# A change to a kernel

A Trainium2 kernel in raw Bass. Each change is traced through the code before it is run; then its result is given, and at the end why.

## The inputs

From the reference program:

~~~python
kernel_name = 'mk_macaron_d1_jaxref_r4_d1dc18'
~~~

The reference program's inputs, by name, type and shape:

~~~text
L0_attn_x: float32 [16, 512, 256]
L0_attn_Wq: float32 [256, 256]
L0_attn_bq: float32 [256]
L0_attn_Wk: float32 [256, 256]
L0_attn_bk: float32 [256]
L0_attn_Wv: float32 [256, 256]
L0_attn_bv: float32 [256]
L0_attn_Wo: float32 [256, 256]
L0_attn_bo: float32 [256]
L0_ffn_sim_matrix: float32 [256, 16]
L0_ffn_gates: float32 [16]
L0_ffn_q_proj: float32 [16, 256, 64]
L0_ffn_k_proj: float32 [16, 256, 64]
L0_ffn_v_proj: float32 [16, 256, 64]
L0_ffn_o_proj: float32 [16, 64, 256]
~~~

## The kernel

This version passes the check below. Parts that the changes do not touch are left out, as marked.

~~~python
from contextlib import ExitStack
import concourse.bass as bass
from concourse import mybir
F32 = mybir.dt.float32
ALU = mybir.AluOpType
ACT = mybir.ActivationFunctionType
ds = bass.ds
P = 128
NB, T, D = 16, 512, 256
KC = D // P
TPB = T // P
TILES = NB * TPB
H, HD = 16, D // 16
HG = 4
GROUPS = H // HG
STEPS = NB * GROUPS
UNITS = HG * TPB
E, ED = 16, 64
QKV = 3 * ED
TOPK = 31
ROUNDS = (TOPK + 7) // 8
LAST = TOPK - 8 * (ROUNDS - 1) - 1
SLOTS = 16
RING = 8
TOP_LAG, EXP_LAG, OUT_LAG, CTX_LAG = 3, 4, 5, 6
LAG_B = 5
LAG_A = 5
RINGX = 12
CHUNKS = E // 2
CTXW = HG * (HD + 1)
BIG = 3.0e38
MASKED = -1.0e30
START = {"a": 3, "b": 0}
BANK = {
    "ctxT": (-1, 2), "x": (0, 1), "hT": (2, 1), "lg": (2, 2),
    "ch0": (6, 2), "ch1": (7, 1), "ch2": (7, 2), "ch3": (8, 1), "ch4": (8, 2), "ch5": (9, 1), "ch6": (9, 2),
    "ch7": (10, 1), "qkT": (11, 1), "sc": (11, 2), "pT": (15, 1), "pv": (15, 2), "mixT0": (16, 1),
    "mixT1": (16, 2), "y": (17, 1), "xn": (18, 2),
}
ONLY_A, ONLY_B = ("ctxT", "x"), ("xn",)
def fill(job, key, t, last=False):
    keys = [k for k in BANK if k not in (ONLY_B if job == "a" else ONLY_A)]
    def time(k):
        return 2 * BANK[k][0] + BANK[k][1]
    own = keys.index(key)
    after = 0 if last else sum(time(k) + 2 * SLOTS < time(key) for k in keys)
    still = 0 if isinstance(t, int) and t == 0 else sum(time(k) - 2 * SLOTS > time(key) for k in keys)
    return t * len(keys) + (own + after - still)
def fills(job):
    return TILES * (len(BANK) - len(ONLY_B if job == "a" else ONLY_A))
def build(nc, x, wqk, bqk, wv, bv, wo, bo, sim, gates, wf, wof, out):
    with ExitStack() as ctx:
        def sb(name, *shape):
            return ctx.enter_context(nc.sbuf_tensor(name, list(shape), F32))
        def bank(name):
            return ctx.enter_context(nc.psum_tensor(name, [P, 512], F32))
        def sem(name):
            return ctx.enter_context(nc.semaphore(name))
        ident = sb("ident", P, P)
# ... lines 60 to 62 left out
        minus_one = sb("minus_one", P, E)
# ... lines 64 to 80 left out
        QT = sb("QT", P, T)
        KT = sb("KT", P, T)
        VT = sb("VT", HG * HD, T)
        V1 = sb("V1", P, TPB, HG, 2 * HD)
        cT = sb("cT", P, P)
        S = sb("S", P, RING, T)
        W = sb("W", P, 2, T)
        M8 = sb("M8", P, RING, 8 * ROUNDS)
        NM = sb("NM", P, RING, 1)
        MK = sb("MK", P, T)
        EX = sb("EX", P, 2, T)
        PR = sb("PR", P, 4, T)
        PTs = sb("PTs", P, 2, T)
        ctxr = sb("ctxr", P, 2, GROUPS, TPB * CTXW)
        x1r = sb("x1r", P, RINGX * D)
        crec = sb("crec", P, GROUPS, HG)
        ctxn = sb("ctxn", P, GROUPS, HG, HD)
        ctxT = sb("ctxT", P, KC, P)
# ... lines 99 to 146 left out
        jobs = {n: Job(n) for n in "ab"}
        for n, J in jobs.items():
# ... lines 149 to 164 left out
        xn = sb("xn", P, D)
        pS = [bank("pS0"), bank("pS1")]
        pT = [bank("pT0"), bank("pT1")]
        pO = bank("pO")
        pG = bank("pG")
# ... lines 170 to 182 left out
        s_kp, s_ke = sem("s_kp"), sem("s_ke")
        s_vt, s_vte = sem("s_vt"), sem("s_vte")
        s_vp, s_ve = sem("s_vp"), sem("s_ve")
        s_sc = sem("s_sc")
        s_ev = sem("s_ev")
        s_tk = sem("s_tk")
        s_nm = sem("s_nm")
        s_ex = sem("s_ex")
        s_ge = sem("s_ge")
        s_pr = sem("s_pr")
        s_prd = sem("s_prd")
        s_pt = sem("s_pt")
        s_pe = sem("s_pe")
        s_pv = sem("s_pv")
        s_oc = sem("s_oc")
        s_ot = sem("s_ot")
        s_o = sem("s_o")
        PASSES = 2 * ROUNDS - 1
        TH = 8 * (ROUNDS - 1) + LAST
        block = ctx.enter_context(nc.Block())
        def wait(eng, s, v):
            if not isinstance(v, int) or v > 0:
                eng.wait_ge(s, v)
        def held(eng, *counts):
            for s, v in counts:
                wait(eng, s, v)
            eng.sem_inc(s_passed[eng.engine], 1)
        def emit(eng, step):
            none = (None, None)
            step(eng, None, False, False, none, (0, None), None)
            with eng.Fori(1, LAG_B - 1) as t:
                step(eng, None, False, False, none, (t, t - 1), None)
            step(eng, None, False, False, none, (LAG_B - 1, LAG_B - 2), 0)
            step(eng, 0, True, False, none, (LAG_B, LAG_B - 1), 1)
            with eng.Fori(1, LAG_A) as s:
                step(eng, s, True, True, none, (s + LAG_B, s + LAG_B - 1), s + 1)
            s = LAG_A
            step(eng, s, True, True, (0, None), (s + LAG_B, s + LAG_B - 1), s + 1)
            with eng.Fori(LAG_A + 1, STEPS - LAG_B) as s:
                step(eng, s, True, True, (s - LAG_A, s - LAG_A - 1), (s + LAG_B, s + LAG_B - 1), s + 1)
            s = STEPS - LAG_B
            step(eng, s, True, True, (s - LAG_A, s - LAG_A - 1), (None, TILES - 1), s + 1)
            with eng.Fori(STEPS - LAG_B + 1, STEPS) as s:
                step(eng, s, True, True, (s - LAG_A, s - LAG_A - 1), none, s + 1)
            step(eng, STEPS, False, True, (STEPS - LAG_A, STEPS - LAG_A - 1), none, None)
            with eng.Fori(STEPS + 1 - LAG_A, TILES) as t:
                step(eng, None, False, False, (t, t - 1), none, None)
            step(eng, None, False, False, (None, TILES - 1), none, None)
        def both(a, b, j):
            out = []
            for n, (t, before) in (("a", a), ("b", b)):
                if before is not None:
                    out.append((jobs[n], before, j - START[n] + SLOTS, t is None))
                if t is not None:
                    out.append((jobs[n], t, j - START[n], False))
            return out
        def masked(eng, s, l):
            if l < 0:
                s, l = s - 1, l + UNITS
            if isinstance(s, int) and s < 0:
                return
            if l % HG == HG - 1:
                wait(eng, s_prd, s * TPB + (l // HG + 1))
            else:
                wait(eng, s_pr, s * (UNITS - TPB) + (l // HG * (HG - 1) + l % HG + 1))
        def lagged(s, j, lag, attn, prev):
            if (j >= lag and not attn) or (j < lag and not prev):
                return None
            return s * UNITS + (j - lag)
        x_t = x.rearrange("b (n p) d -> (b n) p d", p=P)
        out_t = out.rearrange("b (n p) d -> (b n) p d", p=P)
        LOADS = 6
        @block.sync
        def _(sp):
# ... lines 257 to 263 left out
            def step(sp, s, attn, prev, a, b, nx):
                if nx is not None:
                    wait(sp, s_ke, nx)
                    wait(sp, s_vte, nx)
                    sp.dma_start(wqk_cur[:], wqk[ds(nx % GROUPS, 1)].rearrange("a p c m -> p (a c) m")
                                 ).then_inc(s_w, 16)
                    sp.dma_start(wv_cur[:], wv[ds(nx % GROUPS, 1)].rearrange("a p c m -> p (a c) m")
                                 ).then_inc(s_w, 16)
                    sp.dma_start(bv_cur[:], bv[ds(nx % GROUPS, 1)].rearrange("a p c -> p (a c)")
                                 ).then_inc(s_w, 16)
                    sp.dma_start(bqk_cur[:], bqk[ds(nx % GROUPS, 1)].rearrange("a p c -> p (a c)")
                                 ).then_inc(s_w, 16)
                    wait(sp, s_vt, nx)
                    nb = nx // GROUPS
                    last = isinstance(s, int) and s >= STEPS - LAG_B or (
                        s is not None and not isinstance(s, int) and s.min_val >= STEPS - LAG_B)
                    sp.wait_ge(jobs["b"].sem["read"],
                               fills("b") if last else fill("b", "xn", nb * TPB + TPB - 1) + 1)
                    sp.dma_start(xnT[:], xnT_all[:, ds((nb % 2) * KC * T, KC * T)]
                                 .rearrange("p (c t) -> p c t", c=KC)).then_inc(s_xc, 16)
                t, before = b
                if t is not None:
                    J = jobs["b"]
                    if before is not None:
                        sp.wait_ge(J.sem["full"], fill("b", "y", before) + 1)
                    sp.dma_start(J.x[:, ds((t + 1) % 2 * D, D)], x_t[ds((t + 1) % TILES, 1)]
                                 .rearrange("a p d -> (a p) d")).then_inc(J.sem["x_in"], 16)
                t, before = a
                if before is not None:
                    J = jobs["a"]
                    sp.wait_ge(J.sem["read"], fill("a", "y", before, t is None) + 1)
                    sp.dma_start(out_t[ds(before, 1)].rearrange("a p d -> (a p) d"), y[:]
                                 ).then_inc(J.sem["out_st"], 16)
# ... lines 297 to 300 left out
        def _(pe):
# ... lines 302 to 313 left out
            def x_add(F, two, src, t, ring):
                return nc.tensor.matmul(F[:, 0:D], (ident2 if two else ident)[:], src[:, ds((t % ring) * D, D)],
                                        start=False, stop=True)
            def ffn(J, t, r, part, last):
                q = J.sem
                F = J.F
# ... lines 320 to 386 left out
            def step(pe, s, attn, prev, a, b, nx):
                for j in range(SLOTS):
                    qt, hh = divmod(j, HG)
                    if attn:
                        u = s * UNITS + j
                        if j == 0:
                            pe.wait_ge(s_ke, s + 1)
                        wait(pe, s_ev, u - 1)
                        r0 = 32 * hh
                        nc.tensor.matmul(pS[j % 2][:], QT[r0:r0 + HD, qt * P:(qt + 1) * P], KT[r0:r0 + HD, :],
# ... lines 397 to 400 left out
                    if u is not None:
                        lj = (j - OUT_LAG) % SLOTS
                        masked(pe, s, j - OUT_LAG)
                        wait(pe, s_pe, u - 1)
                        for c in range(TPB):
                            mm = nc.tensor.transpose(pT[lj % 2][:, c * P:(c + 1) * P],
                                                     PR[:, lj % 4, c * P:(c + 1) * P], ident[:])
                        mm.then_inc(s_pt, 1)
                    if lagged(s, j, CTX_LAG, attn, prev) is not None and (j - CTX_LAG) % HG == HG - 1:
                        lq = (j - CTX_LAG) % SLOTS // HG
                        n = (s if j >= CTX_LAG else s - 1) * TPB + lq
                        pe.wait_ge(s_oc, n + 1)
                        wait(pe, s_o, n)
                        if lq == 2:
                            pe.wait_ge(s_ke, s + 1)
                        elif attn:
                            pe.wait_ge(s_ve, s + 1)
                        nc.tensor.transpose(pG[:, 0:P], cT[:], ident[:]).then_inc(s_ot, 1)
                    for J, t, r, last in both(a, b, j):
                        ffn(J, t, r, 2, last)
                    if attn and j == 4:
                        held(pe, (s_vte, s + 1))
                        w = HG * HD
                        for n in range(TPB):
                            mm = nc.tensor.transpose(pG[:, n * w:(n + 1) * w], VT[:, n * P:(n + 1) * P],
                                                     ident[0:w, 0:w])
                        mm.then_inc(s_vp, 1)
                    if u is not None:
                        lq, lh = divmod(lj, HG)
                        if lj == 0:
                            pe.wait_ge(s_ve, s + 1)
                        if lh == 0:
                            wait(pe, s_oc, (s if j >= OUT_LAG else s - 1) * TPB + lq)
                        pe.wait_ge(s_pe, u + 1)
                        for c in range(TPB):
                            mm = nc.tensor.matmul(pO[32 * lh:32 * lh + 32, 0:P], V1[:, c, lh, :],
                                                  PTs[:, lj % 2, c * P:(c + 1) * P],
                                                  start=c == 0, stop=c == TPB - 1)
                        mm.then_inc(s_pv, 1)
                    if attn and j == 3:
                        pe.wait_ge(s_ke, s + 1)
                        wait(pe, s_o, s * TPB - 1)
                        for c in range(KC):
                            mm = nc.tensor.matmul(pG[0:HG * HD, :], wv_cur[:, c, :], xnT[:, c, :],
                                                  start=c == 0, stop=c == KC - 1)
                        mm.then_inc(s_vt, 1)
                    if nx is not None and j == 14:
                        pe.wait_ge(s_w, 64 * (nx + 1))
                        pe.wait_ge(s_xc, 16 * (nx + 1))
                        if attn:
                            pe.wait_ge(s_o, s * TPB + 2)
                        for c in range(KC):
                            mm = nc.tensor.matmul(pG[:, :], wqk_cur[:, c, :], xnT[:, c, :], start=c == 0,
                                                  stop=c == KC - 1)
# ... lines 455 to 463 left out
        def _(act):
# ... lines 465 to 468 left out
            def ffn(J, t, r, part, last):
                q = J.sem
                F = J.F
                x_now = J.x[:, ds((t % 2) * D, D)]
                if J.n == "b" and (r, part) == (0, 1):
                    held(act, (q["x_in"], (t + 1) * 16))
                    nc.scalar.activation(J.junk[:], x_now, ACT.Copy, accum_out=J.sm[:]).then_inc(q["x_sum"], 1)
                if (r, part) == (0, 2):
                    held(act, (q["x_mean"], t + 1))
                    nc.scalar.activation(J.junk[:], x_now, ACT.Square, bias=J.mn[:], accum_out=J.vs[:]
                                         ).then_inc(q["x_sq"], 1)
                if (r, part) == (1, 2):
                    held(act, (q["x_bias"], t + 1))
                    nc.scalar.activation(J.h[:], x_now, ACT.Identity, scale=J.rstd[:], bias=J.nmr[:]
                                         ).then_inc(q["h_norm"], 1)
                    act.wait_ge(q["h_norm"], t + 1)
                    nc.scalar.activation(J.junk[:], J.h[:], ACT.Square, accum_out=J.ss[:]).then_inc(q["h_sq"], 1)
                if (r, part) == (5, 2):
                    act.wait_ge(q["gate"], 7 * t + 7)
                    nc.scalar.activation(J.eg[:], J.RL[:], ACT.Exp, bias=J.nv[:]).then_inc(q["gate_exp"], 1)
                if (r, part) == (6, 1):
                    act.wait_ge(q["gate_em"], t + 1)
                    nc.scalar.activation(J.junk[:, 0:E], J.em[:], ACT.Copy, accum_out=J.gs[:]
                                         ).then_inc(q["gate_sum"], 1)
                if (r, part) == (14, 2):
                    act.wait_ge(q["sc_nmax"], t + 1)
                    nc.scalar.activation(J.Pf[:], J.Sr[:], ACT.Exp, bias=J.nm[:], scale=ED ** -0.5,
                                         accum_out=J.rs[:]).then_inc(q["sc_exp"], 1)
                if J.n == "b" and (r, part) == (17, 2):
                    held(act, (q["y_mean"], t + 1))
                    nc.scalar.activation(J.junk[:], x1r[:, ds((t % RINGX) * D, D)], ACT.Square, bias=mny[:],
                                         accum_out=vsy[:]).then_inc(q["y_sq"], 1)
                if J.n == "b" and (r, part) == (18, 1):
                    held(act, (q["y_bias"], t + 1))
                    nc.scalar.activation(xn[:], x1r[:, ds((t % RINGX) * D, D)], ACT.Identity, scale=rstdx[:],
                                         bias=nmrx[:]).then_inc(q["xn_norm"], 1)
                key = [k for k in BANK if BANK[k] == (r, part) and k not in (ONLY_B if J.n == "a" else ONLY_A)]
                if not key:
# ... lines 507 to 556 left out
            def step(act, s, attn, prev, a, b, nx):
                for j in range(SLOTS):
                    if attn:
                        u = s * UNITS + j
                        act.wait_ge(s_sc, u + 1)
                        masked(act, s, j - RING)
                        nc.scalar.copy(S[:, j % RING, :], pS[j % 2][:]).then_inc(s_ev, 1)
                    u = lagged(s, j, EXP_LAG, attn, prev)
                    if u is not None:
                        lj = (j - EXP_LAG) % SLOTS
                        act.wait_ge(s_nm, u + 1)
                        masked(act, s, j - EXP_LAG - 2)
                        nc.scalar.activation(EX[:, lj % 2, :], S[:, lj % RING, :], ACT.Exp, bias=NM[:, lj % RING, :],
                                             scale=HD ** -0.5).then_inc(s_ex, 1)
                    for J, t, r, last in both(a, b, j):
                        ffn(J, t, r, 1, last)
                    u = lagged(s, j, OUT_LAG, attn, prev)
                    if u is not None:
                        lj = (j - OUT_LAG) % SLOTS
                        act.wait_ge(s_pt, u + 1)
                        wait(act, s_pv, u - 1)
                        nc.scalar.copy(PTs[:, lj % 2, :], pT[lj % 2][:]).then_inc(s_pe, 1)
                    if lagged(s, j, CTX_LAG, attn, prev) is not None and (j - CTX_LAG) % HG == HG - 1:
                        lq = (j - CTX_LAG) % SLOTS // HG
                        ls = s if j >= CTX_LAG else s - 1
                        if not isinstance(ls, int) and ls.min_val >= LAG_A or isinstance(ls, int) and ls >= LAG_A:
                            act.wait_ge(jobs["a"].sem["ctx_norm"], ls - LAG_A + 1)
                        act.wait_ge(s_ot, ls * TPB + lq + 1)
                        nc.scalar.copy(ctxr[:, ds((ls // GROUPS) % 2, 1), ds(ls % GROUPS, 1),
                                            lq * CTXW:(lq + 1) * CTXW].rearrange("p a g (h e) -> p (a g h) e", h=HG),
                                       pG[:, 0:P].rearrange("p (h e) -> p h e", h=HG)[:, :, 0:HD + 1]
                                       ).then_inc(s_o, 1)
                    for J, t, r, last in both(a, b, j):
                        ffn(J, t, r, 2, last)
                    if u is not None and lj % HG == HG - 1:
                        n = (s if j >= OUT_LAG else s - 1) * TPB + lj // HG
                        act.wait_ge(s_pv, u + 1)
                        wait(act, s_ot, n)
                        nc.scalar.copy(cT[:], pO[:, 0:P]).then_inc(s_oc, 1)
                    if attn and j == 3:
                        act.wait_ge(s_vt, s + 1)
                        nc.scalar.activation(VT[:], pG[0:HG * HD, :], ACT.Identity, bias=bv_cur[:]).then_inc(s_vte, 1)
                    if attn and j == 4:
                        act.wait_ge(s_vp, s + 1)
                        wait(act, s_pv, s * UNITS)
                        nc.scalar.copy(V1[:, :, :, 0:HD],
                                       pG[:, 0:D].rearrange("p (n h d) -> p n h d", n=TPB, h=HG)).then_inc(s_ve, 1)
                    if nx is not None and j == 15:
                        act.wait_ge(s_qp, nx + 1)
                        if attn:
                            act.wait_ge(s_sc, (s + 1) * UNITS)
                        nc.scalar.activation(QT[:], pG[:], ACT.Identity, bias=bqk_cur[:, 0:1]).then_inc(s_qe, 1)
                        act.wait_ge(s_kp, nx + 1)
                        nc.scalar.activation(KT[:], pG[:], ACT.Identity, bias=bqk_cur[:, 1:2]).then_inc(s_ke, 1)
            emit(act, step)
        @block.vector
        def _(dve):
# ... lines 614 to 616 left out
            for n in "ab":
                J = jobs[n]
# ... lines 619 to 635 left out
            nc.vector.memset(M8[:], 0.0).then_inc(s_ini, 1)
            dve.wait_ge(s_ini, 4)
            dve.wait_ge(s_cst, 3)
            nc.vector.memset(M8[:], 0.0).then_inc(s_const, 1)
            dve.wait_ge(s_sig, 1)
            def ffn(J, t, r, last):
                q = J.sem
                if r == 4:
                    wait(dve, q["read"], fill(J.n, "lg", t) + 1)
                    nc.vector.tensor_tensor(J.L[:], J.Lr[:], sig[:], ALU.subtract).then_inc(q["lg"], 1)
                    held(dve, (q["lg"], t + 1))
                    nc.vector.max(J.v8[:], J.L[:]).then_inc(q["lg_top"], 1)
                    dve.wait_ge(q["lg_top"], t + 1)
                    nc.vector.tensor_copy(J.mr8[:, 0:2], J.v8[:, 0:2]).then_inc(q["lg_pair"], 1)
                    held(dve, (q["lg_pair"], t + 1))
                    nc.vector.match_replace(J.R[:], J.mr8[:], J.L[:], -BIG).then_inc(q["lg_repl"], 1)
                if r == 13:
                    held(dve, (q["read"], fill(J.n, "sc", t) + 1))
                    nc.vector.reduce_max(J.mxr[:], J.Sr[:], axis=mybir.AxisListType.X).then_inc(q["sc_max"], 1)
            def keep(s, j, attn, prev):
                v = lagged(s, j, EXP_LAG, attn, prev)
                l = (j - EXP_LAG) % SLOTS
                if v is None or l % HG != HG - 1:
                    return
                dve.wait_ge(s_ex, v + 1)
                wait(dve, s_pt, v - 3)
                nc.vector.scalar_tensor_tensor(
                    out=PR[:, l % 4, :], in0=S[:, l % RING, :], scalar=M8[:, l % RING, TH:TH + 1],
                    in1=EX[:, l % 2, :], op0=ALU.is_ge, op1=ALU.mult).then_inc(s_prd, 1)
            def step(dve, s, attn, prev, a, b, nx):
                for j in range(SLOTS):
                    u = lagged(s, j, TOP_LAG, attn, prev)
                    if u is not None and j % 2 == 1:
                        done = u * PASSES
                        src = [S[:, (j - TOP_LAG + i) % RING, :] for i in range(2)]
                        for k in range(PASSES):
                            if k == 4:
                                keep(s, j, attn, prev)
                            for i in range(2):
                                m = M8[:, (j - TOP_LAG + i) % RING, k // 2 * 8:k // 2 * 8 + 8]
                                if k == 0:
                                    held(dve, (s_ev, u + i + 1))
                                else:
                                    held(dve, (s_tk, done + 2 * k + i - 1))
                                if k % 2 == 0:
                                    nc.vector.max(m, src[i]).then_inc(s_tk, 1)
                                else:
                                    to = W[:, i, :]
                                    nc.vector.match_replace(to, m, src[i], -BIG).then_inc(s_tk, 1)
                                    src[i] = to
                    elif u is None and prev and j < EXP_LAG:
                        dve.wait_ge(s_tk, s * UNITS * PASSES)
                        keep(s, j, attn, prev)
                    for J, t, r, last in both(a, b, j):
                        ffn(J, t, r, last)
            emit(dve, step)
        @block.gpsimd
        def _(pool):
            nc.gpsimd.memset(ident[:], 0.0).then_inc(s_cst, 1)
            nc.gpsimd.memset(ones[:], 1.0)
            nc.gpsimd.memset(minus_half[:], -0.5)
# ... lines 697 to 708 left out
            def rstd(src, v1, v2, op1, op2, guarded, out, src_ready, guard_ready, out_ready, t):
                held(pool, (src_ready, t + 1))
                ops = (op1,) if op2 is None else (op1, op2)
                nc.gpsimd.tensor_scalar(guarded[:], src[:], v1, v2, *ops).then_inc(guard_ready, 1)
                pool.wait_ge(guard_ready, t + 1)
                nc.gpsimd.tensor_tensor(out[:], guarded[:], minus_half[:, 0:1], ALU.pow).then_inc(out_ready, 1)
            def ffn(J, t, r, last):
                q = J.sem
                if J.n == "a" and r == -2:
                    held(pool, (s_o, (t // TPB) * (GROUPS * TPB) + GROUPS * TPB))
                    c = ctxr[:, ds((t // TPB) % 2, 1), :, ds((t % TPB) * CTXW, CTXW)].rearrange(
                        "p a g (h e) -> p (a g) h e", h=HG)
                    nc.gpsimd.tensor_tensor(crec[:], c[:, :, :, HD],
                                            minus_one[:].rearrange("p (g h) -> p g h", g=GROUPS), ALU.pow
                                            ).then_inc(q["ctx_rec"], 1)
                    held(pool, (q["ctx_rec"], t + 1))
                    nc.gpsimd.tensor_tensor(ctxn[:], c[:, :, :, 0:HD],
                                            crec[:].unsqueeze(3).broadcast_to([P, GROUPS, HG, HD]),
                                            ALU.mult).then_inc(q["ctx_norm"], 1)
                if r == 0:
                    held(pool, (q["x_sum"], t + 1) if J.n == "b" else (q["read"], fill("a", "x", t) + 1))
# ... lines 730 to 749 left out
                if r == 6:
                    pool.wait_ge(q["gate"], 7 * t + 7)
                    pool.wait_ge(q["gate_exp"], t + 1)
                    nc.gpsimd.tensor_tensor(J.em[:], J.eg[:], J.mk[:], ALU.mult).then_inc(q["gate_em"], 1)
                    pool.wait_ge(q["gate_sum"], t + 1)
                    pool.wait_ge(q["gate_sum"], t + 1)
                    nc.gpsimd.tensor_tensor(J.rgs[:], J.gs[:], minus_one[:, 0:1], ALU.pow).then_inc(q["gate_rec"], 1)
                    held(pool, (q["gate_rec"], t + 1))
                    nc.gpsimd.tensor_scalar(J.rw[:], J.em[:], J.rgs[:], None, ALU.mult).then_inc(q["rw"], 1)
                if r in (8, 9, 10):
                    k = r - 7
                    pool.wait_ge(q["read"], fill(J.n, f"ch{2 * k + 1}", t) + 1)
                    if k > 1:
                        pool.wait_ge(q["qkv_add"], 4 * t + k - 1)
                    nc.gpsimd.tensor_tensor(J.MX[:, 0:4, :], J.MX[:, 0:4, :], J.MX[:, 4 * k:4 * k + 4, :], ALU.add
                                            ).then_inc(q["qkv_add"], 1)
                if r == 10:
                    pool.wait_ge(q["qkv_add"], 4 * t + 3)
                    nc.gpsimd.tensor_tensor(J.MX[:, 0:2, :], J.MX[:, 0:2, :], J.MX[:, 2:4, :], ALU.add
                                            ).then_inc(q["qkv_add"], 1)
# ... lines 770 to 772 left out
                    nc.gpsimd.tensor_tensor(J.vall[:, ds(t % TPB, 1), :].rearrange("p a d -> p (a d)"),
                                            J.MX[:, 0, 2 * ED:QKV], J.MX[:, 1, 2 * ED:QKV], ALU.add
                                            ).then_inc(q["v_ready"], 1)
                if r == 14:
                    held(pool, (q["sc_max"], t + 1))
                    nc.gpsimd.tensor_scalar(J.nm[:], J.mxr[:], -ED ** -0.5, None, ALU.mult).then_inc(q["sc_nmax"], 1)
                if r == 15:
                    pool.wait_ge(q["sc_exp"], t + 1)
                    nc.gpsimd.tensor_tensor(J.rrs[:], J.rs[:], minus_one[:, 0:1], ALU.pow).then_inc(q["sc_rec"], 1)
                    held(pool, (q["sc_rec"], t + 1))
                    nc.gpsimd.tensor_scalar(J.rwn[:], J.rw[:], J.rrs[:], None, ALU.mult).then_inc(q["rw_sum"], 1)
                    pool.wait_ge(q["read"], fill(J.n, "pv", t, last) + 1)
                    pool.wait_ge(q["rw_sum"], t + 1)
                    nc.gpsimd.tensor_tensor(J.mix[:], J.att[:].unsqueeze(1).broadcast_to([P, E, ED]),
                                            J.rwn[:].unsqueeze(2).broadcast_to([P, E, ED]), ALU.mult
                                            ).then_inc(q["mix"], 1)
                if J.n == "b" and r == 17:
                    held(pool, (q["read"], fill("b", "y", t, last) + 1))
                    nc.gpsimd.tensor_scalar(mny[:], smy[:], -1.0 / D, None, ALU.mult).then_inc(q["y_mean"], 1)
                    rstd(vsy, 1.0 / D, 1e-5, ALU.mult, ALU.add, vex, rstdx, q["y_sq"], q["y_eps"], q["y_rstd"], t)
                    held(pool, (q["y_rstd"], t + 1))
                    nc.gpsimd.tensor_scalar(nmrx[:], mny[:], rstdx[:], None, ALU.mult).then_inc(q["y_bias"], 1)
            def step(pool, s, attn, prev, a, b, nx):
                for j in range(SLOTS):
                    u = lagged(s, j, OUT_LAG, attn, prev)
                    lj = (j - OUT_LAG) % SLOTS
                    if u is not None and lj % HG < HG - 1:
                        n = (s if j >= OUT_LAG else s - 1) * (UNITS - TPB) + (lj // HG * (HG - 1) + lj % HG)
                        held(pool, (s_pr, n), (s_tk, u * PASSES + (2 * PASSES - 1 if lj % 2 == 0 else PASSES)))
                        nc.gpsimd.tensor_scalar(MK[:], S[:, lj % RING, :], M8[:, lj % RING, TH:TH + 1], None,
                                                ALU.is_ge).then_inc(s_ge, 1)
                        pool.wait_ge(s_ge, n + 1)
                        pool.wait_ge(s_ex, u + 1)
                        wait(pool, s_pt, u - 3)
                        nc.gpsimd.tensor_tensor(PR[:, lj % 4, :], MK[:], EX[:, lj % 2, :], ALU.mult
                                                ).then_inc(s_pr, 1)
                    u = lagged(s, j, EXP_LAG, attn, prev)
                    if u is not None:
                        lj = (j - EXP_LAG) % SLOTS
                        held(pool, (s_tk, u * PASSES + 1 if lj % 2 == 0 else u * PASSES - PASSES + 2))
                        nc.gpsimd.tensor_scalar(NM[:, lj % RING, :], M8[:, lj % RING, 0:1], -HD ** -0.5, None,
                                                ALU.mult).then_inc(s_nm, 1)
                    for J, t, r, last in both(a, b, j):
                        ffn(J, t, r, last)
            emit(pool, step)
def kernel(**inputs):
# ... lines 819 to 826 left out
    def by_chunk(w):
        return w.reshape(-1, P, w.shape[-1]).transpose(1, 0, 2)
# ... lines 829 to 845 left out
    args = [nc.dram_tensor(f"in_{k}", a.shape, mybir.dt.from_np(a.dtype), kind="ExternalInput").ap()
            for k, a in arrays.items()]
    out = nc.dram_tensor("out_y", (NB, T, D), F32, kind="ExternalOutput").ap()
# ... lines 849 to 852 left out
~~~

## The check

Each version is built for the chip and then run in the instruction-level simulator with its race detector on. The run must end, and the outputs must be finite and agree with the reference within bounds. A version can fail by a data race, a semaphore race, a deadlock, NaN or inf, wrong values, a read of memory that it has not written, or a refusal by the build. The simulator fills memory that was never written with NaN and refuses most reads of bytes that still belong to an earlier tile.

## Change 1, to the kernel above

~~~diff
--- before.py
+++ after.py
@@ -22,20 +22,21 @@
 LAST = TOPK - 8 * (ROUNDS - 1) - 1
 SLOTS = 16
 RING = 8
-TOP_LAG, EXP_LAG, OUT_LAG, CTX_LAG = 3, 4, 5, 6
+TOP_LAG, EXP_LAG, MASK_LAG, OUT_LAG, PV_LAG, CTX_LAG = 3, 4, 5, 6, 7, 8
+RINGE = 4
 LAG_B = 5
 LAG_A = 5
-RINGX = 12
+RINGX = 10
 CHUNKS = E // 2
 CTXW = HG * (HD + 1)
 BIG = 3.0e38
 MASKED = -1.0e30
 START = {"a": 3, "b": 0}
 BANK = {
-    "ctxT": (-1, 2), "x": (0, 1), "hT": (2, 1), "lg": (2, 2),
-    "ch0": (6, 2), "ch1": (7, 1), "ch2": (7, 2), "ch3": (8, 1), "ch4": (8, 2), "ch5": (9, 1), "ch6": (9, 2),
-    "ch7": (10, 1), "qkT": (11, 1), "sc": (11, 2), "pT": (15, 1), "pv": (15, 2), "mixT0": (16, 1),
-    "mixT1": (16, 2), "y": (17, 1), "xn": (18, 2),
+    "ctxT": (-1, 2), "x": (0, 1), "hT": (2, 2), "lg": (3, 1),
+    "ch0": (8, 1), "ch1": (8, 2), "ch2": (9, 1), "ch3": (9, 2), "ch4": (10, 1), "ch5": (10, 2), "ch6": (11, 1),
+    "ch7": (11, 2), "qkT": (13, 1), "sc": (13, 2), "pT": (16, 2), "pv": (17, 1), "mixT0": (18, 1),
+    "mixT1": (18, 2), "y": (19, 1), "xn": (21, 2),
 }
 ONLY_A, ONLY_B = ("ctxT", "x"), ("xn",)
 def fill(job, key, t, last=False):
@@ -88,8 +89,7 @@
         M8 = sb("M8", P, RING, 8 * ROUNDS)
         NM = sb("NM", P, RING, 1)
         MK = sb("MK", P, T)
-        EX = sb("EX", P, 2, T)
-        PR = sb("PR", P, 4, T)
+        EX = sb("EX", P, RINGE, T)
         PTs = sb("PTs", P, 2, T)
         ctxr = sb("ctxr", P, 2, GROUPS, TPB * CTXW)
         x1r = sb("x1r", P, RINGX * D)
@@ -387,6 +387,11 @@
             def step(pe, s, attn, prev, a, b, nx):
                 for j in range(SLOTS):
                     qt, hh = divmod(j, HG)
+                    if lagged(s, j, CTX_LAG, attn, prev) is not None and (j - CTX_LAG) % HG == HG - 1:
+                        lq = (j - CTX_LAG) % SLOTS // HG
+                        n = (s if j >= CTX_LAG else s - 1) * TPB + lq
+                        pe.wait_ge(s_oc, n + 1)
+                        nc.tensor.transpose(pO[:, P:2 * P], cT[:], ident[:]).then_inc(s_ot, 1)
                     if attn:
                         u = s * UNITS + j
                         if j == 0:
@@ -404,42 +409,33 @@
                         wait(pe, s_pe, u - 1)
                         for c in range(TPB):
                             mm = nc.tensor.transpose(pT[lj % 2][:, c * P:(c + 1) * P],
-                                                     PR[:, lj % 4, c * P:(c + 1) * P], ident[:])
+                                                     EX[:, lj % RINGE, c * P:(c + 1) * P], ident[:])
                         mm.then_inc(s_pt, 1)
-                    if lagged(s, j, CTX_LAG, attn, prev) is not None and (j - CTX_LAG) % HG == HG - 1:
-                        lq = (j - CTX_LAG) % SLOTS // HG
-                        n = (s if j >= CTX_LAG else s - 1) * TPB + lq
-                        pe.wait_ge(s_oc, n + 1)
-                        wait(pe, s_o, n)
-                        if lq == 2:
-                            pe.wait_ge(s_ke, s + 1)
-                        elif attn:
-                            pe.wait_ge(s_ve, s + 1)
-                        nc.tensor.transpose(pG[:, 0:P], cT[:], ident[:]).then_inc(s_ot, 1)
                     for J, t, r, last in both(a, b, j):
                         ffn(J, t, r, 2, last)
-                    if attn and j == 4:
+                    if attn and j == 6:
                         held(pe, (s_vte, s + 1))
                         w = HG * HD
                         for n in range(TPB):
                             mm = nc.tensor.transpose(pG[:, n * w:(n + 1) * w], VT[:, n * P:(n + 1) * P],
                                                      ident[0:w, 0:w])
                         mm.then_inc(s_vp, 1)
+                    u = lagged(s, j, PV_LAG, attn, prev)
                     if u is not None:
+                        lj = (j - PV_LAG) % SLOTS
                         lq, lh = divmod(lj, HG)
                         if lj == 0:
                             pe.wait_ge(s_ve, s + 1)
                         if lh == 0:
-                            wait(pe, s_oc, (s if j >= OUT_LAG else s - 1) * TPB + lq)
+                            wait(pe, s_o, (s if j >= PV_LAG else s - 1) * TPB + lq)
                         pe.wait_ge(s_pe, u + 1)
                         for c in range(TPB):
                             mm = nc.tensor.matmul(pO[32 * lh:32 * lh + 32, 0:P], V1[:, c, lh, :],
                                                   PTs[:, lj % 2, c * P:(c + 1) * P],
                                                   start=c == 0, stop=c == TPB - 1)
                         mm.then_inc(s_pv, 1)
-                    if attn and j == 3:
+                    if attn and j == 4:
                         pe.wait_ge(s_ke, s + 1)
-                        wait(pe, s_o, s * TPB - 1)
                         for c in range(KC):
                             mm = nc.tensor.matmul(pG[0:HG * HD, :], wv_cur[:, c, :], xnT[:, c, :],
                                                   start=c == 0, stop=c == KC - 1)
@@ -448,7 +444,7 @@
                         pe.wait_ge(s_w, 64 * (nx + 1))
                         pe.wait_ge(s_xc, 16 * (nx + 1))
                         if attn:
-                            pe.wait_ge(s_o, s * TPB + 2)
+                            pe.wait_ge(s_ve, s + 1)
                         for c in range(KC):
                             mm = nc.tensor.matmul(pG[:, :], wqk_cur[:, c, :], xnT[:, c, :], start=c == 0,
                                                   stop=c == KC - 1)
@@ -473,32 +469,32 @@
                 if J.n == "b" and (r, part) == (0, 1):
                     held(act, (q["x_in"], (t + 1) * 16))
                     nc.scalar.activation(J.junk[:], x_now, ACT.Copy, accum_out=J.sm[:]).then_inc(q["x_sum"], 1)
-                if (r, part) == (0, 2):
+                if (r, part) == (1, 1):
                     held(act, (q["x_mean"], t + 1))
                     nc.scalar.activation(J.junk[:], x_now, ACT.Square, bias=J.mn[:], accum_out=J.vs[:]
                                          ).then_inc(q["x_sq"], 1)
-                if (r, part) == (1, 2):
+                if (r, part) == (2, 1):
                     held(act, (q["x_bias"], t + 1))
                     nc.scalar.activation(J.h[:], x_now, ACT.Identity, scale=J.rstd[:], bias=J.nmr[:]
                                          ).then_inc(q["h_norm"], 1)
                     act.wait_ge(q["h_norm"], t + 1)
                     nc.scalar.activation(J.junk[:], J.h[:], ACT.Square, accum_out=J.ss[:]).then_inc(q["h_sq"], 1)
-                if (r, part) == (5, 2):
+                if (r, part) == (6, 1):
                     act.wait_ge(q["gate"], 7 * t + 7)
                     nc.scalar.activation(J.eg[:], J.RL[:], ACT.Exp, bias=J.nv[:]).then_inc(q["gate_exp"], 1)
-                if (r, part) == (6, 1):
+                if (r, part) == (7, 1):
                     act.wait_ge(q["gate_em"], t + 1)
                     nc.scalar.activation(J.junk[:, 0:E], J.em[:], ACT.Copy, accum_out=J.gs[:]
                                          ).then_inc(q["gate_sum"], 1)
-                if (r, part) == (14, 2):
+                if (r, part) == (16, 1):
                     act.wait_ge(q["sc_nmax"], t + 1)
                     nc.scalar.activation(J.Pf[:], J.Sr[:], ACT.Exp, bias=J.nm[:], scale=ED ** -0.5,
                                          accum_out=J.rs[:]).then_inc(q["sc_exp"], 1)
-                if J.n == "b" and (r, part) == (17, 2):
+                if J.n == "b" and (r, part) == (20, 1):
                     held(act, (q["y_mean"], t + 1))
                     nc.scalar.activation(J.junk[:], x1r[:, ds((t % RINGX) * D, D)], ACT.Square, bias=mny[:],
                                          accum_out=vsy[:]).then_inc(q["y_sq"], 1)
-                if J.n == "b" and (r, part) == (18, 1):
+                if J.n == "b" and (r, part) == (21, 1):
                     held(act, (q["y_bias"], t + 1))
                     nc.scalar.activation(xn[:], x1r[:, ds((t % RINGX) * D, D)], ACT.Identity, scale=rstdx[:],
                                          bias=nmrx[:]).then_inc(q["xn_norm"], 1)
@@ -564,10 +560,20 @@
                     u = lagged(s, j, EXP_LAG, attn, prev)
                     if u is not None:
                         lj = (j - EXP_LAG) % SLOTS
-                        act.wait_ge(s_nm, u + 1)
-                        masked(act, s, j - EXP_LAG - 2)
-                        nc.scalar.activation(EX[:, lj % 2, :], S[:, lj % RING, :], ACT.Exp, bias=NM[:, lj % RING, :],
-                                             scale=HD ** -0.5).then_inc(s_ex, 1)
+                        act.wait_ge(s_nm, (s if j >= EXP_LAG else s - 1) * (UNITS // 2) + (lj // 2 + 1))
+                        wait(act, s_pt, u - (RINGE - 1))
+                        nc.scalar.activation(EX[:, lj % RINGE, :], S[:, lj % RING, :], ACT.Exp,
+                                             bias=NM[:, lj % RING, :], scale=HD ** -0.5).then_inc(s_ex, 1)
+                    if lagged(s, j, CTX_LAG, attn, prev) is not None and (j - CTX_LAG) % HG == HG - 1:
+                        lq = (j - CTX_LAG) % SLOTS // HG
+                        ls = s if j >= CTX_LAG else s - 1
+                        if not isinstance(ls, int) and ls.min_val >= LAG_A or isinstance(ls, int) and ls >= LAG_A:
+                            act.wait_ge(jobs["a"].sem["ctx_norm"], ls - LAG_A + 1)
+                        act.wait_ge(s_ot, ls * TPB + lq + 1)
+                        nc.scalar.copy(ctxr[:, ds((ls // GROUPS) % 2, 1), ds(ls % GROUPS, 1),
+                                            lq * CTXW:(lq + 1) * CTXW].rearrange("p a g (h e) -> p (a g h) e", h=HG),
+                                       pO[:, P:2 * P].rearrange("p (h e) -> p h e", h=HG)[:, :, 0:HD + 1]
+                                       ).then_inc(s_o, 1)
                     for J, t, r, last in both(a, b, j):
                         ffn(J, t, r, 1, last)
                     u = lagged(s, j, OUT_LAG, attn, prev)
@@ -576,27 +582,18 @@
                         act.wait_ge(s_pt, u + 1)
                         wait(act, s_pv, u - 1)
                         nc.scalar.copy(PTs[:, lj % 2, :], pT[lj % 2][:]).then_inc(s_pe, 1)
-                    if lagged(s, j, CTX_LAG, attn, prev) is not None and (j - CTX_LAG) % HG == HG - 1:
-                        lq = (j - CTX_LAG) % SLOTS // HG
-                        ls = s if j >= CTX_LAG else s - 1
-                        if not isinstance(ls, int) and ls.min_val >= LAG_A or isinstance(ls, int) and ls >= LAG_A:
-                            act.wait_ge(jobs["a"].sem["ctx_norm"], ls - LAG_A + 1)
-                        act.wait_ge(s_ot, ls * TPB + lq + 1)
-                        nc.scalar.copy(ctxr[:, ds((ls // GROUPS) % 2, 1), ds(ls % GROUPS, 1),
-                                            lq * CTXW:(lq + 1) * CTXW].rearrange("p a g (h e) -> p (a g h) e", h=HG),
-                                       pG[:, 0:P].rearrange("p (h e) -> p h e", h=HG)[:, :, 0:HD + 1]
-                                       ).then_inc(s_o, 1)
                     for J, t, r, last in both(a, b, j):
                         ffn(J, t, r, 2, last)
+                    u = lagged(s, j, PV_LAG, attn, prev)
+                    lj = (j - PV_LAG) % SLOTS
                     if u is not None and lj % HG == HG - 1:
-                        n = (s if j >= OUT_LAG else s - 1) * TPB + lj // HG
+                        n = (s if j >= PV_LAG else s - 1) * TPB + lj // HG
                         act.wait_ge(s_pv, u + 1)
-                        wait(act, s_ot, n)
                         nc.scalar.copy(cT[:], pO[:, 0:P]).then_inc(s_oc, 1)
-                    if attn and j == 3:
+                    if attn and j == 4:
                         act.wait_ge(s_vt, s + 1)
                         nc.scalar.activation(VT[:], pG[0:HG * HD, :], ACT.Identity, bias=bv_cur[:]).then_inc(s_vte, 1)
-                    if attn and j == 4:
+                    if attn and j == 6:
                         act.wait_ge(s_vp, s + 1)
                         wait(act, s_pv, s * UNITS)
                         nc.scalar.copy(V1[:, :, :, 0:HD],
@@ -640,6 +637,11 @@
             dve.wait_ge(s_sig, 1)
             def ffn(J, t, r, last):
                 q = J.sem
+                if J.n == "a" and r == -3:
+                    held(dve, (s_o, (t // TPB) * (GROUPS * TPB) + GROUPS * TPB))
+                    nc.vector.reciprocal(crec[:], ctxr[:, ds((t // TPB) % 2, 1), :, ds((t % TPB) * CTXW, CTXW)]
+                                         .rearrange("p a g (h e) -> p (a g) h e", h=HG)[:, :, :, HD]
+                                         ).then_inc(q["ctx_rec"], 1)
                 if r == 4:
                     wait(dve, q["read"], fill(J.n, "lg", t) + 1)
                     nc.vector.tensor_tensor(J.L[:], J.Lr[:], sig[:], ALU.subtract).then_inc(q["lg"], 1)
@@ -649,30 +651,36 @@
                     nc.vector.tensor_copy(J.mr8[:, 0:2], J.v8[:, 0:2]).then_inc(q["lg_pair"], 1)
                     held(dve, (q["lg_pair"], t + 1))
                     nc.vector.match_replace(J.R[:], J.mr8[:], J.L[:], -BIG).then_inc(q["lg_repl"], 1)
-                if r == 13:
+                if r == 14:
                     held(dve, (q["read"], fill(J.n, "sc", t) + 1))
                     nc.vector.reduce_max(J.mxr[:], J.Sr[:], axis=mybir.AxisListType.X).then_inc(q["sc_max"], 1)
             def keep(s, j, attn, prev):
-                v = lagged(s, j, EXP_LAG, attn, prev)
-                l = (j - EXP_LAG) % SLOTS
+                v = lagged(s, j, MASK_LAG + 1, attn, prev)
+                l = (j - MASK_LAG - 1) % SLOTS
                 if v is None or l % HG != HG - 1:
                     return
                 dve.wait_ge(s_ex, v + 1)
-                wait(dve, s_pt, v - 3)
                 nc.vector.scalar_tensor_tensor(
-                    out=PR[:, l % 4, :], in0=S[:, l % RING, :], scalar=M8[:, l % RING, TH:TH + 1],
-                    in1=EX[:, l % 2, :], op0=ALU.is_ge, op1=ALU.mult).then_inc(s_prd, 1)
+                    out=EX[:, l % RINGE, :], in0=S[:, l % RING, :], scalar=M8[:, l % RING, TH:TH + 1],
+                    in1=EX[:, l % RINGE, :], op0=ALU.is_ge, op1=ALU.mult).then_inc(s_prd, 1)
             def step(dve, s, attn, prev, a, b, nx):
                 for j in range(SLOTS):
                     u = lagged(s, j, TOP_LAG, attn, prev)
+                    if j % 2 == 1:
+                        if u is None and prev and j < MASK_LAG + 1:
+                            dve.wait_ge(s_tk, s * UNITS * PASSES)
+                        keep(s, j, attn, prev)
                     if u is not None and j % 2 == 1:
                         done = u * PASSES
-                        src = [S[:, (j - TOP_LAG + i) % RING, :] for i in range(2)]
+                        r0 = (j - TOP_LAG) % RING
+                        src = [S[:, r0 + i, :] for i in range(2)]
                         for k in range(PASSES):
-                            if k == 4:
-                                keep(s, j, attn, prev)
+                            if k == 2:
+                                dve.wait_ge(s_tk, done + 2)
+                                nc.vector.tensor_scalar(NM[:, r0:r0 + 2, 0], M8[:, r0:r0 + 2, 0], -HD ** -0.5, None,
+                                                        ALU.mult).then_inc(s_nm, 1)
                             for i in range(2):
-                                m = M8[:, (j - TOP_LAG + i) % RING, k // 2 * 8:k // 2 * 8 + 8]
+                                m = M8[:, r0 + i, k // 2 * 8:k // 2 * 8 + 8]
                                 if k == 0:
                                     held(dve, (s_ev, u + i + 1))
                                 else:
@@ -683,9 +691,6 @@
                                     to = W[:, i, :]
                                     nc.vector.match_replace(to, m, src[i], -BIG).then_inc(s_tk, 1)
                                     src[i] = to
-                    elif u is None and prev and j < EXP_LAG:
-                        dve.wait_ge(s_tk, s * UNITS * PASSES)
-                        keep(s, j, attn, prev)
                     for J, t, r, last in both(a, b, j):
                         ffn(J, t, r, last)
             emit(dve, step)
@@ -715,13 +720,9 @@
             def ffn(J, t, r, last):
                 q = J.sem
                 if J.n == "a" and r == -2:
-                    held(pool, (s_o, (t // TPB) * (GROUPS * TPB) + GROUPS * TPB))
+                    held(pool, (q["ctx_rec"], t + 1))
                     c = ctxr[:, ds((t // TPB) % 2, 1), :, ds((t % TPB) * CTXW, CTXW)].rearrange(
                         "p a g (h e) -> p (a g) h e", h=HG)
-                    nc.gpsimd.tensor_tensor(crec[:], c[:, :, :, HD],
-                                            minus_one[:].rearrange("p (g h) -> p g h", g=GROUPS), ALU.pow
-                                            ).then_inc(q["ctx_rec"], 1)
-                    held(pool, (q["ctx_rec"], t + 1))
                     nc.gpsimd.tensor_tensor(ctxn[:], c[:, :, :, 0:HD],
                                             crec[:].unsqueeze(3).broadcast_to([P, GROUPS, HG, HD]),
                                             ALU.mult).then_inc(q["ctx_norm"], 1)
@@ -751,19 +752,19 @@
                     pool.wait_ge(q["gate"], 7 * t + 7)
                     pool.wait_ge(q["gate_exp"], t + 1)
                     nc.gpsimd.tensor_tensor(J.em[:], J.eg[:], J.mk[:], ALU.mult).then_inc(q["gate_em"], 1)
-                    pool.wait_ge(q["gate_sum"], t + 1)
+                if r == 7:
                     pool.wait_ge(q["gate_sum"], t + 1)
                     nc.gpsimd.tensor_tensor(J.rgs[:], J.gs[:], minus_one[:, 0:1], ALU.pow).then_inc(q["gate_rec"], 1)
                     held(pool, (q["gate_rec"], t + 1))
                     nc.gpsimd.tensor_scalar(J.rw[:], J.em[:], J.rgs[:], None, ALU.mult).then_inc(q["rw"], 1)
-                if r in (8, 9, 10):
-                    k = r - 7
+                if r in (10, 11, 12):
+                    k = r - 9
                     pool.wait_ge(q["read"], fill(J.n, f"ch{2 * k + 1}", t) + 1)
                     if k > 1:
                         pool.wait_ge(q["qkv_add"], 4 * t + k - 1)
                     nc.gpsimd.tensor_tensor(J.MX[:, 0:4, :], J.MX[:, 0:4, :], J.MX[:, 4 * k:4 * k + 4, :], ALU.add
                                             ).then_inc(q["qkv_add"], 1)
-                if r == 10:
+                if r == 12:
                     pool.wait_ge(q["qkv_add"], 4 * t + 3)
                     nc.gpsimd.tensor_tensor(J.MX[:, 0:2, :], J.MX[:, 0:2, :], J.MX[:, 2:4, :], ALU.add
                                             ).then_inc(q["qkv_add"], 1)
@@ -773,45 +774,40 @@
                     nc.gpsimd.tensor_tensor(J.vall[:, ds(t % TPB, 1), :].rearrange("p a d -> p (a d)"),
                                             J.MX[:, 0, 2 * ED:QKV], J.MX[:, 1, 2 * ED:QKV], ALU.add
                                             ).then_inc(q["v_ready"], 1)
-                if r == 14:
+                if r == 15:
                     held(pool, (q["sc_max"], t + 1))
                     nc.gpsimd.tensor_scalar(J.nm[:], J.mxr[:], -ED ** -0.5, None, ALU.mult).then_inc(q["sc_nmax"], 1)
-                if r == 15:
+                if r == 16:
                     pool.wait_ge(q["sc_exp"], t + 1)
                     nc.gpsimd.tensor_tensor(J.rrs[:], J.rs[:], minus_one[:, 0:1], ALU.pow).then_inc(q["sc_rec"], 1)
                     held(pool, (q["sc_rec"], t + 1))
                     nc.gpsimd.tensor_scalar(J.rwn[:], J.rw[:], J.rrs[:], None, ALU.mult).then_inc(q["rw_sum"], 1)
+                if r == 17:
                     pool.wait_ge(q["read"], fill(J.n, "pv", t, last) + 1)
                     pool.wait_ge(q["rw_sum"], t + 1)
                     nc.gpsimd.tensor_tensor(J.mix[:], J.att[:].unsqueeze(1).broadcast_to([P, E, ED]),
                                             J.rwn[:].unsqueeze(2).broadcast_to([P, E, ED]), ALU.mult
                                             ).then_inc(q["mix"], 1)
-                if J.n == "b" and r == 17:
+                if J.n == "b" and r == 19:
                     held(pool, (q["read"], fill("b", "y", t, last) + 1))
                     nc.gpsimd.tensor_scalar(mny[:], smy[:], -1.0 / D, None, ALU.mult).then_inc(q["y_mean"], 1)
+                if J.n == "b" and r == 20:
                     rstd(vsy, 1.0 / D, 1e-5, ALU.mult, ALU.add, vex, rstdx, q["y_sq"], q["y_eps"], q["y_rstd"], t)
                     held(pool, (q["y_rstd"], t + 1))
                     nc.gpsimd.tensor_scalar(nmrx[:], mny[:], rstdx[:], None, ALU.mult).then_inc(q["y_bias"], 1)
             def step(pool, s, attn, prev, a, b, nx):
                 for j in range(SLOTS):
-                    u = lagged(s, j, OUT_LAG, attn, prev)
-                    lj = (j - OUT_LAG) % SLOTS
+                    u = lagged(s, j, MASK_LAG, attn, prev)
+                    lj = (j - MASK_LAG) % SLOTS
                     if u is not None and lj % HG < HG - 1:
-                        n = (s if j >= OUT_LAG else s - 1) * (UNITS - TPB) + (lj // HG * (HG - 1) + lj % HG)
+                        n = (s if j >= MASK_LAG else s - 1) * (UNITS - TPB) + (lj // HG * (HG - 1) + lj % HG)
                         held(pool, (s_pr, n), (s_tk, u * PASSES + (2 * PASSES - 1 if lj % 2 == 0 else PASSES)))
                         nc.gpsimd.tensor_scalar(MK[:], S[:, lj % RING, :], M8[:, lj % RING, TH:TH + 1], None,
                                                 ALU.is_ge).then_inc(s_ge, 1)
                         pool.wait_ge(s_ge, n + 1)
                         pool.wait_ge(s_ex, u + 1)
-                        wait(pool, s_pt, u - 3)
-                        nc.gpsimd.tensor_tensor(PR[:, lj % 4, :], MK[:], EX[:, lj % 2, :], ALU.mult
+                        nc.gpsimd.tensor_tensor(EX[:, lj % RINGE, :], MK[:], EX[:, lj % RINGE, :], ALU.mult
                                                 ).then_inc(s_pr, 1)
-                    u = lagged(s, j, EXP_LAG, attn, prev)
-                    if u is not None:
-                        lj = (j - EXP_LAG) % SLOTS
-                        held(pool, (s_tk, u * PASSES + 1 if lj % 2 == 0 else u * PASSES - PASSES + 2))
-                        nc.gpsimd.tensor_scalar(NM[:, lj % RING, :], M8[:, lj % RING, 0:1], -HD ** -0.5, None,
-                                                ALU.mult).then_inc(s_nm, 1)
                     for J, t, r, last in both(a, b, j):
                         ffn(J, t, r, last)
             emit(pool, step)
~~~

### Trace

1. Hunks in order.
- Constants: MASK_LAG=5, OUT_LAG=6, PV_LAG=7, CTX_LAG=8, RINGE=4, RINGX 12 to 10; `BANK` fills move later.
- SBUF: PR goes, EX grows from 2 to 4 slots.
- PE: the cT transpose goes to `pO[:, P:2 * P]` at the head of the slot; transposes read EX; V matmul at j=4, V transposes at j=6; PV runs at lag 7 and waits on s_o; the QK matmul waits on s_ve.
- ACT: ffn stages shift; exp waits on half-rate s_nm and on s_pt; the ctxr copy moves forward; the cT copy loses its s_ot wait.
- DVE: reciprocal into crec, reduce_max at r=14, in-place `keep`, paired NM writes.
- Pool: crec and NM work removed, stages shifted, mask in place in EX.

2. Space: PR frees 8 KiB, EX takes 4 KiB, x1r frees 2 KiB per partition. Use shrinks.

3. Does the fill count still match the issue order? With time 2r+part: ctxT 0, x 1, hT 6, lg 7, ch0..ch7 17 to 24, qkT 27, sc 28, pT 34, pv 35, mixT0 37, mixT1 38, y 39, xn 44. The list is ascending. One step is 32. Ties across tiles: hT+32=38 with mixT1, lg+32=39 with y. `after` and `still` use strict comparisons, so the older tile counts first, and `both` appends `before` first. These agree. For b's xn, hT and lg of t+1 come first (38 and 39 < 44): slots 2 and 3 before slot 5.

4. Is xn ready for the next step? At s=3, nx=4, nb=1, tile 7 is needed; `before` in b is s+4=7, and xn is at r=21, slot 5. QK is at j=14. In the prologue, nx=0 occurs with b=(4,3), and tile 3 is needed. At s=59, `fills("b")` covers the last tile. No shortfall.

5. pO now holds both PV and the cT transpose. Could ACT read this bank while PE writes it? PV units with lh=3 fall at j=2,6,10,14. ACT there waits `act.wait_ge(s_pv, u + 1)`, copies cT and raises s_oc. PE's next pO write is the transpose at j=3,7,11,15 after `pe.wait_ge(s_oc, n + 1)`. At j=7, lq=3, n=4(s-1)+3, so s_oc must reach 4s. ACT then waits s_ot and copies. The next PV (j=7, lj=0, lq=0) waits s_o at least 4s, exactly that copy. At j=3 the PV wait is 4(s-1)+3, met by the lq=2 copy. Every handover in the bank is semaphored.

6. Do the has_written bits suffer? The Trainium skill's PSUM page says a first matmul clears the bits of the whole bank in the quadrants it writes. The transpose runs only after four closed PV groups, and each new PV starts with `start=c == 0` in its own quadrant. No partial sum is open across it.

7. cT lost `wait(act, s_ot, n)`. ACT rewrites cT at j=10, but at j=7 it already waited `act.wait_ge(s_ot, ls * TPB + lq + 1)`, the read of the older cT. Closed by that line.

8. pG: V matmul at j=4 waits s_ke s+1 (K read out). V transposes wait s_vte. QK at 14 waits s_ve, after ACT's V1 copy. The removed s_o waits guarded ctx data no longer in pG. V1 is overwritten at ACT j=6 after `wait(act, s_pv, s * UNITS)`; unit 15 of the old step has PV at PE j=6. That PV needs s_pe from ACT j=5, so there is no cycle; PV lj=0 at j=7 waits s_ve.

9. EX slots. exp of u waits s_pt at u-3, meaning unit u-4 is transposed; EX has four slots, so exact. The Pool mask waits s_ex u+1, DVE `keep` waits s_ex v+1, and PE's transpose waits `masked`. The mask reads and writes the same elements, so no neighbour is touched. Unit 3: exp at ACT j=7, keep at DVE j=9, transpose at PE j=9, S reuse at ACT j=11 under masked(l=3). No wait points forward to its own waiter.

10. Does keep see a finished threshold? Unit 3 is searched at DVE j=5; the search at j=7 waits on s_tk past 4·PASSES before keep at j=9. Unit 15 of the old step is searched at j=1 and kept at j=5, with j=3 in between. In step 64, j=3 has no search, and `dve.wait_ge(s_tk, s * UNITS * PASSES)` covers it. Columns written for u+8 wait on s_ev, which followed the mask of u.

11. NM: j odd gives r0 in {0,2,4,6} (j=1: -2%8=6), so r0+2 never exceeds 8. At k=2, s_tk done+2 means both first maxima are complete. ACT's count: units 0 and 1 wait 8s+1, units 2 and 3 wait 8s+2; units 14 and 15 at j=2,3 wait 8(s-1)+8, supplied at DVE j=1. Old NM readers finished before s_ev of u+8, through s_ex and the mask. Old and new values match in formula.

12. crec: DVE writes at a's r=-3 (j=0), waiting s_o 16 for t=0 at step 5; step 3's last copy is in step 4 at j=7, so it does not stall. Shape is [P,4,4] on both sides. Could tile t+1's reciprocal overtake Pool's read for t? DVE has no direct ctx_norm wait, but at r=4 of tile t it waits `fill(J.n, "lg", t) + 1` on read. That evacuation follows tile t's ctxT, which is made from ctxn; PE's wait on ctx_norm is in left-out lines. The order is transitive. ctxr halves: ls=4nb+8 requires ctx_norm 4nb+4, the last reader of that half.

13. x1r with ten slots: b writes tile s+4 at step s, slot 3, over tile s-6. Its visible use as a's r=0 input is step s-1, slot 3 (t=s-6). The evacuation of that fill precedes on ACT. Which tile a's y adds is left out; `x_add` takes a ring argument, fitting J.x with 2. A y read of x1r would be at slot 6 and would clash, but no printed line shows one.

14. Shifted stages: gate exp (6,1), em Pool 6, sum (7,1), rw Pool 7, ch0 (8,1); adds at 10, 11, 12 wait ch3, ch5, ch7 at 9, 10, 11; qkT 13, max 14, nm 15, exp (16,1), rwn 16, pv (17,1), mix 17, y 19, Pool 19, ACT 20, Pool 20, ACT 21. Each producer precedes its consumer. The unprinted Pool stages at r=1..5 may now wait on ACT one slot later; if r=1 waited x_sq for a at j=4, ACT reaches a's (1,1) at j=4 before b's (20,1), since a comes first in `both`, so y_mean from Pool j=3 does not close a cycle.

15. Weighing: no fault follows from printed lines. The riskiest new access is the transpose into pO beside PV, closed by s_oc before it and `wait(pe, s_o, ...)` at lh=0 after it. Remaining doubt is the ten-slot x1r and the left-out ffn parts. The forecast is that the version passes.

Verdict before the run: it passes the check (chance of passing: 85 in 100).

### Result

The version passed the check.

## Why change 1 passed

A near version failed with a data race:

~~~text
PsumBankConflict: PSUM bank conflict (core 0): PE WRITE(pO) and the earlier Activation READ(pO) both use PSUM bank 6, partitions 0-31, and nothing orders them: the earlier instruction is Activation instruction #241 and engine PE is only synchronized with Activation instructions through #239.
Prior Instruction I-4057 : ACT TensorCopy wait:S[s_ot]>=1 out=[dt.float32@ctxr_set:[[2176, 128], [1, 68]]] in=[dt.float32@pO_set+128:[[512, 128], [32, 4], [1, 17]]]  update:S[s_o]++1
[cut]
~~~

From that version to this one (the hunks that bear on the fault; 3 others are left out):

~~~diff
--- before.py
+++ after.py
@@ -388,4 +388,9 @@
                 for j in range(SLOTS):
                     qt, hh = divmod(j, HG)
+                    if lagged(s, j, CTX_LAG, attn, prev) is not None and (j - CTX_LAG) % HG == HG - 1:
+                        lq = (j - CTX_LAG) % SLOTS // HG
+                        n = (s if j >= CTX_LAG else s - 1) * TPB + lq
+                        pe.wait_ge(s_oc, n + 1)
+                        nc.tensor.transpose(pO[:, P:2 * P], cT[:], ident[:]).then_inc(s_ot, 1)
                     if attn:
                         u = s * UNITS + j
@@ -407,10 +412,4 @@
                                                      EX[:, lj % RINGE, c * P:(c + 1) * P], ident[:])
                         mm.then_inc(s_pt, 1)
-                    if lagged(s, j, CTX_LAG, attn, prev) is not None and (j - CTX_LAG) % HG == HG - 1:
-                        lq = (j - CTX_LAG) % SLOTS // HG
-                        n = (s if j >= CTX_LAG else s - 1) * TPB + lq
-                        pe.wait_ge(s_oc, n + 1)
-                        wait(pe, s_o, n)
-                        nc.tensor.transpose(pO[:, P:2 * P], cT[:], ident[:]).then_inc(s_ot, 1)
                     for J, t, r, last in both(a, b, j):
                         ffn(J, t, r, 2, last)
@@ -429,5 +428,5 @@
                             pe.wait_ge(s_ve, s + 1)
                         if lh == 0:
-                            wait(pe, s_oc, (s if j >= PV_LAG else s - 1) * TPB + lq)
+                            wait(pe, s_o, (s if j >= PV_LAG else s - 1) * TPB + lq)
                         pe.wait_ge(s_pe, u + 1)
                         for c in range(TPB):
~~~

The fragile place is `pO`. Columns `0:P` hold PV and `P:2 * P` now hold the cT transpose, so one bank passes PE, ACT, PE, ACT in each group.

The line that keeps it right is `wait(pe, s_o, (s if j >= PV_LAG else s - 1) * TPB + lq)` at `lh == 0`. At s=0, j=11, the transpose of lq=0 runs, then PV of unit 4 (lq=1) needs s_o at 1, which only ACT's copy into `ctxr` raises.

The near version waited there on s_oc. The cT copy meets that count before the transpose starts, and its `wait(pe, s_o, n)` before the transpose covers only earlier copies. The message names the first copy, I-4057 (`s_ot` >= 1, reading `pO_set+128`), against a PE write of `pO` on partitions 0-31. Likely that write is this lh=0 matmul, whose quadrant is 0-31.

Disjoint columns do not help. The rule, in the Trainium skill's PSUM page and in the message, is that two engines must be ordered per bank and quadrant. With the new wait in place, the transpose needs no s_o wait of its own: the PV group before it already waited for the earlier copy, and s_oc covers the read of `0:P`.

On a chip. No chip run of this version is shown, and a pass in the simulator leaves that open.

The trace in hindsight. The forecast was right. Step 5 decided it: it walks slots 3, 7, 11 and 15 and finds s_oc before the transpose and s_o after it. Recounted at j=7, the transpose needs s_oc 4s and the next PV s_o 4s; both hold.

One clause is false: step 13 calls a's r=0 use of `x1r` visible, but no printed line shows job a reading `x1r`; the printed reads are ACT's in job b.

Step 12 rests on a left-out line for PE's wait on ctx_norm. Step 13 rests on left-out lines for job a's reads of `x1r` and for which tile a's y adds. Step 14 poses its r=1 wait as a supposition about unprinted Pool stages. The pass settles these doubts in the simulator: ten slots raised no race, and the shifted stages did not hang.

To carry over. When a second product moves into a PSUM bank already shared by PE and ACT, check that the next PE write in that bank waits on the last ACT read of either column range. A wait on the earlier read alone leaves the later one open.
